# A change to a kernel

A Trainium2 kernel in raw Bass. Each change is traced through the code before it is run; then its result is given, and at the end why.

## The reference

~~~python
import numpy as np
import jax
import jax.numpy as jnp
def _softmax(x, axis=-1):
    return jax.nn.softmax(x, axis=axis)
def _gelu(x):
    return jax.nn.gelu(x, approximate=True)
def _silu(x):
    return jax.nn.silu(x)
def _sigmoid(x):
    return jax.nn.sigmoid(x)
def _layernorm(x, axis=-1, eps=1e-05):
    m = jnp.mean(x, axis=axis, keepdims=True)
    v = jnp.var(x, axis=axis, keepdims=True)
    return (x - m) / jnp.sqrt(v + eps)
def _scatter_add(tgt, idx, src, axis=0):
    return tgt.at[idx].add(src)
def _segment_sum(src, seg, n):
    return jax.ops.segment_sum(src, seg, n)
kernel_name = 'mk_decoder_postln_d1_seqx_r4_d40838'
def setup_inputs(seed: int=0):
    np.random.seed(seed)
    _w = jnp.asarray
    def _rec_inputs():
        import jax
        import jax.numpy as jnp
        _rk = jax.random.key(seed)
        x = -0.0003929 + 0.9999 * jax.random.normal(jax.random.fold_in(_rk, 1), (16, 128, 256), jnp.float32)
        _lenS = 128 - jax.random.randint(jax.random.fold_in(_rk, 7), (16,), 0, max(1, 128 // 4) + 1, jnp.int32)
        _lenS2 = 128 - jax.random.randint(jax.random.fold_in(_rk, 8), (16,), 0, max(1, 128 // 4) + 1, jnp.int32)
        _ctx_1024P = jax.random.normal(jax.random.fold_in(_rk, 11), (16, 16, 256), jnp.float32)
        _ctx_1024c = jax.random.dirichlet(jax.random.fold_in(_rk, 511), 0.3 * jnp.ones((16,), jnp.float32), (16, 128))
        _ctx_1024t = jnp.einsum('bsk,bkd->bsd', _ctx_1024c, _ctx_1024P)
        _ctx_1024t = _ctx_1024t * jax.lax.rsqrt(jnp.mean(jnp.square(_ctx_1024t)) + 1e-12) * 0.953939
        ctx_1024 = 2.81802e-05 + 1.00001 * (_ctx_1024t + 0.3 * jax.random.normal(jax.random.fold_in(_rk, 611), (16, 128, 256), jnp.float32))
        return (x, ctx_1024)
    x, ctx_1024 = _rec_inputs()
    def _L0_attn_setup():
        import jax, jax.numpy as jnp
        import numpy as np
        TWO_PI = 6.283185307179586
        key = jax.random.key(seed)
        k1, k2, k3, k4, k5, k6 = jax.random.split(key, 6)
        B, T, D = (2, 2048, 256)
        x = jax.random.normal(k1, (B, T, D), dtype=jnp.float32)
        s = 1.0 / np.sqrt(D)
        Wk = jax.random.uniform(k2, (D, D), jnp.float32, -s, s)
        Wv = jax.random.uniform(k3, (D, D), jnp.float32, -s, s)
        Wo = jax.random.uniform(k4, (D, D), jnp.float32, -s, s)
        freqs = jax.random.uniform(k5, (D,), jnp.float32, 0.0, TWO_PI)
        return {'x': x, 'Wk': Wk, 'Wv': Wv, 'Wo': Wo, 'freqs': freqs}
    _L0_attn_all = _L0_attn_setup()
    _L0_attn_in = {k: v for k, v in _L0_attn_all.items() if k in ('Wk', 'Wv', 'Wo', 'freqs')}
    del _L0_attn_all
    def _L0_xattn_setup():
        import jax, jax.numpy as jnp
        import numpy as np
        GAMMA = 0.96875
        def _decay_matrix(S):
            idx = jnp.arange(S, dtype=jnp.float32)
            dec = GAMMA ** (idx[:, None] - idx[None, :])
            return jnp.triu(dec).T
        key = jax.random.key(seed)
        kq, kk, kv = jax.random.split(key, 3)
        B, S, D = (8, 512, 256)
        Q = jax.random.normal(kq, (B, S, D), dtype=jnp.float32)
        K = jax.random.normal(kk, (B, S, D), dtype=jnp.float32)
        V = jax.random.normal(kv, (B, S, D), dtype=jnp.float32)
        return {'Q': Q, 'K': K, 'V': V}
    _L0_xattn_all = _L0_xattn_setup()
    _L0_xattn_in = {k: v for k, v in _L0_xattn_all.items() if k in ()}
    del _L0_xattn_all
    def _L0_ffn_setup():
        import jax, jax.numpy as jnp
        import numpy as np
        E = 8
        H = 256
        D = 256
        TOP_K = 2
        key = jax.random.key(seed)
        k0, k1, k2, k3 = jax.random.split(key, 4)
        x = jax.random.normal(k0, (1, 512, H), dtype=jnp.float32)
        router_w = jax.random.normal(k1, (E, H), dtype=jnp.float32) * (1.0 / np.sqrt(H))
        up_proj = jax.random.normal(k2, (E, H, 2 * D), dtype=jnp.float32) * (1.0 / np.sqrt(H))
        down_proj = jax.random.normal(k3, (E, D, H), dtype=jnp.float32) * (1.0 / np.sqrt(D))
        return {'x': x, 'router_w': router_w, 'up_proj': up_proj, 'down_proj': down_proj}
    _L0_ffn_all = _L0_ffn_setup()
    _L0_ffn_in = {k: v for k, v in _L0_ffn_all.items() if k in ('router_w', 'up_proj', 'down_proj')}
    del _L0_ffn_all
    return {'x': x, 'ctx_1024': ctx_1024, 'L0_attn_Wk': _L0_attn_in['Wk'], 'L0_attn_Wv': _L0_attn_in['Wv'], 'L0_attn_Wo': _L0_attn_in['Wo'], 'L0_attn_freqs': _L0_attn_in['freqs'], 'L0_ffn_router_w': _L0_ffn_in['router_w'], 'L0_ffn_up_proj': _L0_ffn_in['up_proj'], 'L0_ffn_down_proj': _L0_ffn_in['down_proj']}
def reference(x, ctx_1024, L0_attn_Wk, L0_attn_Wv, L0_attn_Wo, L0_attn_freqs, L0_ffn_router_w, L0_ffn_up_proj, L0_ffn_down_proj):
    import jax
    import jax.numpy as jnp
    def _L0_attn_ref(x, Wk, Wv, Wo, freqs):
        import jax, jax.numpy as jnp
        import numpy as np
        TWO_PI = 6.283185307179586
        B, T, C = x.shape
        k_real = x @ Wk.T
        v_real = x @ Wv.T
        v = v_real.astype(jnp.complex64)
        t = jnp.arange(T, dtype=jnp.float32)
        rotors = jnp.exp(1j * (t[:, None] * freqs[None, :])).astype(jnp.complex64)
        memory_trace = jnp.cumsum(v * rotors[None, :, :], axis=1)
        retrieved = jnp.real(memory_trace * jnp.conj(rotors)[None, :, :])
        return retrieved @ Wo.T
    def _L0_xattn_ref(Q, K, V):
        import jax, jax.numpy as jnp
        import numpy as np
        GAMMA = 0.96875
        def _decay_matrix(S):
            idx = jnp.arange(S, dtype=jnp.float32)
            dec = GAMMA ** (idx[:, None] - idx[None, :])
            return jnp.triu(dec).T
        B, S, d = Q.shape
        x = jnp.einsum('bsd,btd->bst', Q, K) / d ** 0.5
        Dm = _decay_matrix(S)
        Dm = Dm / jnp.sqrt(jnp.sum(Dm, axis=1))
        x = x * Dm
        v = jnp.maximum(jnp.abs(jnp.sum(x, axis=-1)), 1.0)
        x = x / v[:, None, :]
        return jnp.einsum('bst,btd->bsd', x, V)
    def _L0_ffn_ref(x, router_w, up_proj, down_proj):
        import jax, jax.numpy as jnp
        import numpy as np
        E = 8
        H = 256
        D = 256
        TOP_K = 2
        B, T, _ = x.shape
        xt = x.reshape(-1, H)
        N = xt.shape[0]
        logits = jnp.einsum('nh,eh->ne', xt, router_w)
        probs = jax.nn.softmax(logits, axis=-1)
        scores, expert_idx = jax.lax.top_k(probs, TOP_K)
        scores = scores / jnp.sum(scores, axis=-1, keepdims=True)
        gate = jnp.zeros((N, E), dtype=xt.dtype).at[jnp.arange(N)[:, None], expert_idx].add(scores)
        h = jnp.einsum('nh,ehd->end', xt, up_proj)
        hidden = jax.nn.silu(h[..., :D]) * h[..., D:]
        out_e = jnp.einsum('end,edh->enh', hidden, down_proj)
        out = jnp.einsum('ne,enh->nh', gate, out_e)
        return out.reshape(B, T, H)
    x = _layernorm(x + _L0_attn_ref(x, L0_attn_Wk, L0_attn_Wv, L0_attn_Wo, L0_attn_freqs), axis=-1)
    x = _layernorm(x + _L0_xattn_ref(x, ctx_1024, ctx_1024), axis=-1)
    x = _layernorm(x + _L0_ffn_ref(x, L0_ffn_router_w, L0_ffn_up_proj, L0_ffn_down_proj), axis=-1)
    return x
_drawn_inputs = setup_inputs
def setup_inputs(seed=0):
    import zlib
    import numpy as np
    out = dict(_drawn_inputs(seed))
    spreads = {}
    factors = {}
    for name, (base, spread) in spreads.items():
        noise = np.random.default_rng([zlib.crc32(name.encode()), seed]).standard_normal(out[name].shape)
        drawn = base * np.exp(spread * noise) if base else spread * noise
        out[name] = jnp.asarray(drawn.astype(out[name].dtype))
    for name, factor in factors.items():
        out[name] = (out[name] * factor).astype(out[name].dtype)
    return out
~~~

## The kernel

This version passes the check below. Parts that the changes do not touch are left out, as marked.

~~~python
from contextlib import ExitStack
import numpy as np
import concourse.bass as bass
from concourse import mybir
ALU = mybir.AluOpType
ACT = mybir.ActivationFunctionType
AX_X = mybir.AxisListType.X
F32 = mybir.dt.float32
F32R = mybir.dt.float32r
F16 = mybir.dt.float16
I32 = mybir.dt.int32
P = 128
B, T, D = 16, 128, 256
KC = D // P
PAIRS = B // 2
E, DH = 8, 256
TOPK = 2
N = B * T
TILES = (N * TOPK + E * (P - 1)) // P
EPS = 1e-5
GAMMA = 0.96875
MASKED = 1e30
SKIP = 4 * N
ROUND = 12582912.0
TWO_PI = 2.0 * np.pi
TURN_HI = 6.28125
TURN_MID = float(np.float32(np.round((TWO_PI - TURN_HI) * 2.0 ** 21) / 2.0 ** 21))
TURN_LO = float(np.float32(TWO_PI - TURN_HI - TURN_MID))
SIN_MAX = 3.1415925
DVE_ROWS, POOL_ROWS, ACT_ROWS = range(0, 11), range(11, 20), range(20, TOPK * B)
C_DECAY, C_TRI, C_IDENT, C_ONE, C_ROW = 0, P, 2 * P, 3 * P, 3 * P + 1
C_PREF = C_ROW + P
C_END = C_PREF + E
H_STRICT, H_ONES, H_ROW, H_CODE = 0, P, 2 * P, 3 * P
H_END = H_CODE + TOPK * B
W_UP, W_DOWN = 0, KC * 2 * DH
W_END = W_DOWN + KC * D
LATE = 4
FILL = ((0, 3, 2, 0, 0), (7, 4, 3, 5, 0), (15, 0, 0, 0, 3))
AHEAD = 3
RING = 3
UNROLL = 3 * RING
HALF = 63.5
def shape_constants():
    i = np.arange(P)
    decay = np.where(i[:, None] >= i[None, :], GAMMA ** (i[None, :] - i[:, None]).astype(np.float64), 0.0)
    decay = decay / np.sqrt(decay.sum(1))[None, :] / np.sqrt(D)
# ... lines 48 to 51 left out
    c[:, C_ONE] = 1.0
    c[:, C_ROW:C_ROW + P] = i[None, :]
    c[:, C_PREF:C_PREF + E] = E - np.arange(E)[None, :]
    h = np.zeros((P, H_END), np.float16)
    h[:, H_STRICT:H_STRICT + P] = i[:, None] < i[None, :]
    h[:, H_ONES:H_ONES + P] = 1.0
    h[:, H_ROW:H_ROW + P] = i[None, :]
    token = i[:, None] + P * np.arange(B)[None, :]
    h[:, H_CODE:H_CODE + TOPK * B] = np.concatenate([token + 1, -token - 1], axis=1)
    return c, h
def decoder_block(nc, x, xT, ctxt, ctxT, wvT, woT, freq, routerT, weights, consts, halves, out):
    with ExitStack() as scope:
        def sb(name, shape, dt=F32):
            return scope.enter_context(nc.sbuf_tensor(name, shape, dt))
        def ps(name, shape, dt=F32):
            return scope.enter_context(nc.psum_tensor(name, shape, dt))
        def sem(name):
            return scope.enter_context(nc.semaphore(name))
        const = sb("const", [P, C_END])
# ... lines 71 to 76 left out
        turns = sb("turns", [P, 2, D])
        rem = sb("rem", [P, 2, D])
        rotor = sb("rotor", [P, 2, 2, D])
        keep = sb("keep", [P, PAIRS * 2 * D])
        x2_keep = keep[:].rearrange("p (j n) -> p j n", n=2 * D)
        w_in = [keep[:, s * W_END:(s + 1) * W_END] for s in range(2)]
        x_in = [keep[:, 2 * W_END + s * 2 * D:2 * W_END + (s + 1) * 2 * D].rearrange("p (q d) -> p q d", q=2)
                for s in range(2)]
        space = sb("space", [P, PAIRS * TOPK * 2 * D])
        y_all = space[:].rearrange("p (j c n) -> p j c n", j=PAIRS, c=TOPK)
        taken = [8 * 2 * D]
        def part_of_space(words, dt=F32):
            taken[0] += words
            return space[:, taken[0] - words:taken[0]].bitcast(dt)
# ... lines 91 to 98 left out
        st1 = sb("st1", [P, 2, 6])
        mv1 = sb("mv1", [P, 2, 2])
        sd1 = sb("sd1", [P, 2])
        rs1 = sb("rs1", [P, 2])
# ... lines 103 to 110 left out
        st2 = sb("st2", [P, 2, 6])
        mv2 = sb("mv2", [P, 2, 2])
        sd2 = sb("sd2", [P, 2])
        rs2 = sb("rs2", [P, 2])
        x2 = [sb(f"x2_{s}", [P, 2, D]) for s in range(2)]
        x2T = sb("x2T", [P, 2, KC, T])
        logits = sb("logits", [P, B, E])
        eps = sb("eps", [P, 1])
# ... lines 119 to 122 left out
        xT_hi, xT_lo = parts[:, 0:2, :, :], parts[:, 2:4, :, :]
        wv_hi, wv_lo = (parts[:, n:n + 2, :, :].rearrange("p a b c -> p (a b c)").rearrange("p (k d) -> p k d", k=KC)
                        for n in (4, 6))
        shift = [sb(f"shift{s}", [P, 2]) for s in range(2)]
        st_pair, mv_pair, sd_pair, rs_pair = [st1, st2], [mv1, mv2], [sd1, sd2], [rs1, rs2]
        half = sb("half", [P, H_END], F16)
        masked = sb("masked", [P, B, E])
        seen = [logits, masked]
        shifted = sb("shifted", [P, TOPK, B])
        expd = sb("expd", [P, TOPK, B])
# ... lines 133 to 137 left out
        chosen = sb("chosen", [P, B + 1, E], F16)
        tsum = sb("tsum", [P, B])
        tinv = sb("tinv", [P, B])
        gate = sb("gate", [P, TOPK, B])
        need = sb("need", [P, E])
        upto = [sb(f"upto{n}", [P, 2 * E]) for n in range(4)]
        placed = sb("placed", [P, TOPK, B, E])
# ... lines 145 to 155 left out
        tile_hot = part_of_space(TOPK * B * TILES // 2, F16).rearrange("p (n r) -> p n r", r=TILES)
        code = sb("code", [P, TILES])
        coded = sb("coded", [P, TILES])
        token = sb("token", [P, TILES])
        second = sb("second", [P, TILES])
        padding = sb("padding", [P, TILES])
        past = angle[:].rearrange("p h d -> p (h d)")[:, 0:TILES * E].rearrange("p (t e) -> p t e", e=E)
        expert = sb("expert", [P, TILES])
        gather_idx = sb("gather_idx", [P, TILES], I32)
        scatter_idx = sb("scatter_idx", [P, TILES], I32)
        gather_now = [sb(f"gather_now{s}", [P, 1], I32) for s in range(RING)]
        scatter_now = [sb(f"scatter_now{s}", [P, 1], I32) for s in range(RING)]
        expert_idx = sb("expert_idx", [P, TILES], I32)
        xs = [turns[:, 0, :], turns[:, 1, :], rem[:, 0, :]]
        xs_hi, xs_lo, hid_hi, hid_lo = ([parts[:, RING * n + s, :, :] for s in range(RING)] for n in range(4))
        silu, hid = cs[:, 0, :], cs[:, 1, :]
        ys = [x1T[:, 0, :, :].rearrange("p k t -> p (k t)"), x1T[:, 1, :, :].rearrange("p k t -> p (k t)"), x2T[:, 0, :, :].rearrange("p k t -> p (k t)")]
        x2_dram = nc.dram_tensor("x2_dram", (N, D), F32, kind="Internal").ap()
        y_dram = nc.dram_tensor("y_dram", (TOPK * N, D), F32, kind="Internal").ap()
        x2_pairs = x2_dram.rearrange("(j q t) d -> j t q d", q=2, t=T)
        y_pairs = y_dram.rearrange("(c j q t) d -> c j t q d", c=TOPK, q=2, t=T)
        p_v = ps("p_v", [P, 2, D])
        p_c = ps("p_c", [P, 2, 2, D])
        p_y = ps("p_y", [P, 2, D])
# ... lines 180 to 192 left out
        p_down = [p_s[:, 0:D], p_a[:, 0, :], p_r[:, 0:D]]
# ... lines 194 to 198 left out
        carried = sem("carried")
        w_ok = [sem(f"w_ok{s}") for s in range(2)]
        hi_ok, lo_ok = sem("hi_ok"), sem("lo_ok")
        gate_ok, row_no_ok, row_hot2_ok = sem("gate_ok"), sem("row_no_ok"), sem("row_hot2_ok")
        off_ok, row_hot3_ok = sem("off_ok"), sem("row_hot3_ok")
        route, shift_ok, exp_ok, chosen_ok, place_ok = (sem(n) for n in (
            "route", "shift_ok", "exp_ok", "chosen_ok", "place_ok"))
        row_hot_ok, tile_hot_ok, inv_ok, index_ok, x2_saved = (sem(n) for n in (
            "row_hot_ok", "tile_hot_ok", "inv_ok", "index_ok", "x2_saved"))
# ... lines 208 to 210 left out
        ht_ok, hhi_ok, hlo_ok, down_ok, ys_ok = (sem(n) for n in (
            "ht_ok", "hhi_ok", "hlo_ok", "down_ok", "ys_ok"))
        gather_now_ok, scatter_now_ok = sem("gather_now_ok"), sem("scatter_now_ok")
        put_ok = [sem(f"put_ok{s}") for s in range(RING)]
        x2_back = sem("x2_back")
        y_back = [sem(f"y_back{j}") for j in range(PAIRS)]
        y_in_ok = sem("y_in_ok")
        weighed_ok, sum0_ok, r3_ok, st3_ok, mv3_ok, sd3_ok, rs3_ok, shift3_ok, res_ok = (sem(n) for n in (
            "weighed_ok", "sum0_ok", "r3_ok", "st3_ok", "mv3_ok", "sd3_ok", "rs3_ok", "shift3_ok", "res_ok"))
        out_ok = sem("out_ok")
        x_ok = [sem(f"x_ok{s}") for s in range(2)]
        xT_ok = [sem(f"xT_ok{s}") for s in range(2)]
# ... lines 223 to 238 left out
        x2_out = [sem(f"x2_out{s}") for s in range(2)]
        def pipeline(engine, step, first=-1):
            def fixed(i):
                step(i, i % 2, lambda k: 0 <= i + k < PAIRS)
            for i in range(first, 2):
                fixed(i)
            with engine.Fori(1, PAIRS // 2 - 1) as half:
                step(2 * half, 0, lambda k: True)
                step(2 * half + 1, 1, lambda k: True)
            for i in range(PAIRS - 2, PAIRS + 2):
                fixed(i)
        def y_pair(i, c):
            return y_all[:, bass.ds(i, 1), c, :].rearrange("p a (q d) -> p (a q) d", q=2)
        def tile_pipeline(engine, step):
            def fixed(k):
                step(k, lambda d: ((k + d) % RING, (k + d) // RING), lambda d: 0 <= k + d < TILES)
            for k in range(-1, 2 * RING):
                fixed(k)
            last = RING * (TILES // RING - 2)
            with engine.Fori(0, (last - 2 * RING) // UNROLL) as trip:
                for u in range(2 * RING, 2 * RING + UNROLL):
                    step(UNROLL * trip + u, lambda d: ((u + d) % RING, UNROLL // RING * trip + (u + d) // RING),
                         lambda d: True)
            for k in range(last, TILES + 2):
                fixed(k)
        block = scope.enter_context(nc.Block())
        @block.sync
        def _(sp):
# ... lines 267 to 269 left out
            def load(tile, src, ok, j, s):
                sp.dma_start(flat(tile[s]), src[bass.ds(j, 1), :, :].rearrange("a p n -> p (a n)")).then_inc(ok[s], 16)
            def step(i, s, has):
# ... lines 273 to 278 left out
                if has(1):
# ... lines 280 to 282 left out
                    if has(-1):
                        sp.wait_ge(lo_ok, i)
                    load(w_in, weights, w_ok, i + 1, 1 - s)
                if has(-2):
                    sp.wait_ge(x2_ok, i - 1)
                    sp.dma_start(x2_pairs[bass.ds(i - 2, 1), :, :, :].rearrange("a t q d -> t (a q) d"),
                                 x2[s][:]).then_inc(x2_out[s], 16)
                if has(1):
                    if has(-1):
                        sp.wait_ge(sc_ok, i)
                    load(cT_in, ctxT, cT_ok, i + 1, 1 - s)
                    if has(-1):
                        sp.wait_ge(cs_ok, i)
                    load(c_in, ctxt, c_ok, i + 1, 1 - s)
                if has(-2):
                    sp.wait_ge(x2_out[s], 8 * (i - s))
                    sp.sem_inc(x2_free, 1)
            sp.sem_inc(x2_free, 2)
            sp.dma_start(freqs[:], freq).then_inc(freq_in, 16)
            load(xT_in, xT, xT_ok, 0, 0)
            sp.dma_start(wv[:], wvT).then_inc(wv_in, 16)
            sp.dma_start(const[:], consts).then_inc(const_in, 16)
            sp.dma_start(wo[:], woT).then_inc(proj_in, 16)
            step(-1, 1, lambda k: k in (1, 2))
            sp.dma_start(wr[:], routerT).then_inc(router_in, 16)
            sp.dma_start(half[:], halves).then_inc(half_in, 16)
            pipeline(sp, step, 0)
            sp.sem_inc(x2_saved, 1)
            sp.dma_start(x2_keep.rearrange("p j n -> p (j n)").rearrange("p (j q d) -> p (j q) d", q=2, d=D),
                         x2_dram.rearrange("(j t) d -> t j d", t=T)).then_inc(x2_back, 16)
            for s in range(RING):
                sp.wait_ge(put_ok[s], 16 * (TILES // RING))
            def load_rows(j):
                for c in range(TOPK):
                    sp.dma_start(y_all[:, j, c, :].rearrange("p (q d) -> p q d", q=2), y_pairs[c, j]).then_inc(
                        y_back[j], 16)
            for j in range(AHEAD):
                load_rows(j)
            for j in range(PAIRS):
                sp.wait_ge(y_back[j], 32)
                sp.sem_inc(y_in_ok, 1)
                if j + AHEAD < PAIRS:
                    load_rows(j + AHEAD)
            for j in range(PAIRS):
                sp.wait_ge(res_ok, j + 1)
                sp.dma_start(out[j], y_all[:, j, 1, :]).then_inc(out_ok, 16)
            sp.wait_ge(out_ok, 16 * PAIRS)
        @block.tensor
        def _(pe):
# ... lines 332 to 511 left out
        def _(dve):
# ... lines 513 to 565 left out
            def link(ins):
                links[0] += 1
                ins.then_inc(route, 1)
                dve.wait_ge(route, links[0])
# ... lines 570 to 657 left out
                                         ALU.is_equal))
            codes = half[:, H_CODE:H_CODE + TOPK * B].unsqueeze(2).to_broadcast([P, TOPK * B, TILES])
            nc.vector.tensor_tensor(tile_hot, tile_is, codes, ALU.mult).then_inc(tile_hot_ok, 1)
            dve.wait_ge(row_no_ok, 1)
            for n in DVE_ROWS:
                nc.vector.tensor_scalar(row_hot[:, n, :], half[:, H_ROW:H_ROW + P], row_no[:, n:n + 1], None,
                                        ALU.is_equal).then_inc(row_hot_ok, 1)
            dve.wait_ge(inv_ok, 1)
            link(nc.vector.tensor_copy(code[:], p_inv))
# ... lines 667 to 671 left out
                                         upto[3][:, E:].unsqueeze(1).to_broadcast([P, TILES, E]), ALU.is_ge))
            link(nc.vector.tensor_reduce(expert[:], past, AX_X, ALU.add))
            nc.vector.tensor_scalar(expert_idx[:], expert[:], float(E - 1), float(W_END), ALU.min, ALU.mult).then_inc(index_ok, 1)
            nc.vector.tensor_scalar(token[:], coded[:], -1.0, 0.0, ALU.add, ALU.max).then_inc(index_ok, 1)
            nc.vector.tensor_scalar(second[:], code[:], 0.0, float(N), ALU.is_lt, ALU.mult).then_inc(index_ok, 1)
            nc.vector.tensor_scalar(padding[:], code[:], 0.0, float(SKIP), ALU.is_equal, ALU.mult).then_inc(index_ok, 1)
            dve.wait_ge(index_ok, 4)
            link(nc.vector.tensor_tensor(coded[:], token[:], second[:], ALU.add))
            link(nc.vector.tensor_tensor(scatter_idx[:], coded[:], padding[:], ALU.add))
            dve.wait_ge(exp_ok, 1)
            link(nc.vector.tensor_tensor(tsum[:], expd[:, 0, :], expd[:, 1, :], ALU.add))
            link(nc.vector.reciprocal(tinv[:], tsum[:]))
            nc.vector.tensor_tensor(gate[:], expd[:], tinv[:].unsqueeze(1).to_broadcast([P, TOPK, B]), ALU.mult).then_inc(gate_ok, 1)
            def tile(k, at, has):
                if has(1):
                    s, _ = at(1)
                    dve.wait_ge(xhi_ok, k + 2)
                    nc.vector.tensor_tensor(xs_lo[s], p_xt, xs_hi[s].bitcast(F32), ALU.subtract).then_inc(xlo_ok, 1)
                if has(4):
                    s, _ = at(1)
                    nc.vector.tensor_copy(gather_now[s][:], gather_idx[:, bass.ds(k + 4, 1)]).then_inc(gather_now_ok, 1)
                if has(0):
                    s, _ = at(0)
# ... lines 695 to 699 left out
                if has(-1):
                    s, _ = at(-1)
                    dve.wait_ge(hhi_ok, k)
                    nc.vector.tensor_tensor(hid_lo[s], p_ht, hid_hi[s].bitcast(F32), ALU.subtract).then_inc(hlo_ok, 1)
                if has(-2):
                    s, _ = at(-2)
                    if has(-5):
                        dve.wait_ge(put_ok[s], 16 * at(-2)[1])
                    nc.vector.tensor_copy(scatter_now[s][:], scatter_idx[:, bass.ds(k - 2, 1)]).then_inc(scatter_now_ok, 1)
            tile_pipeline(dve, tile)
            def finish(i, s, has):
                if has(0):
                    dve.wait_ge(sum0_ok, i + 1)
                    for q in range(2):
                        last = nc.vector.scalar_tensor_tensor(
                            y_pair(i, 0)[:, q, :], y_pair(i, 1)[:, q, :], gate[:, 1, bass.ds(2 * i + q, 1)],
                            y_pair(i, 0)[:, q, :], ALU.mult, ALU.add)
                    last.then_inc(r3_ok, 1)
                if has(-1):
                    dve.wait_ge(sd3_ok, i)
                    nc.vector.reciprocal(rs_pair[1 - s][:], sd_pair[1 - s][:]).then_inc(rs3_ok, 1)
                if has(0):
                    dve.wait_ge(r3_ok, i + 1)
                    dve.sem_inc(carried, 1)
                    for q in range(2):
                        nc.vector.bn_stats(st_pair[s][:, q, :], y_pair(i, 0)[:, q, :]).then_inc(st3_ok, 1)
                if has(-1):
                    dve.wait_ge(rs3_ok, i)
                    nc.vector.scalar_tensor_tensor(shift[1 - s][:], mv_pair[1 - s][:, :, 0], -1.0, rs_pair[1 - s][:],
                                                   ALU.mult, ALU.mult).then_inc(shift3_ok, 1)
                if has(0):
                    dve.wait_ge(st3_ok, 2 * i + 2)
                    dve.sem_inc(carried, 1)
                    for q in range(2):
                        nc.vector.bn_aggr(mv_pair[s][:, q, :], st_pair[s][:, q, :]).then_inc(mv3_ok, 1)
            pipeline(dve, finish, 0)
        @block.scalar
        def _(act):
            act.wait_ge(wv_in, 16)
            nc.scalar.activation(wv_hi, wv[:], ACT.Copy).then_inc(wvhi_ok, 1)
            for h in range(2):
                if h == 1:
                    act.wait_ge(xT_ok[1], 16)
                    nc.scalar.activation(xT_hi, xT_in[1], ACT.Copy).then_inc(xThi_ok, 1)
                act.wait_ge(sine_ok, h + 1)
                nc.scalar.activation(rotor[:, h, 1, :], angle[:, h, :], ACT.Sin).then_inc(rotor_ok, 1)
# ... lines 746 to 748 left out
            def step(i, s, has):
                if has(-1):
                    act.wait_ge(mv1_ok, 2 * i)
                    nc.scalar.activation(sd1[:], mv1[:, :, 1], ACT.Sqrt, bias=eps[:]).then_inc(sd1_ok, 1)
                    act.wait_ge(t1_ok, i)
                    nc.scalar.activation(x1T[:], p_t[:], ACT.Copy).then_inc(x1T_ok, 1)
                if has(-2):
                    act.wait_ge(mv2_ok, 2 * i - 2)
                    nc.scalar.activation(sd2[:], mv2[:, :, 1], ACT.Sqrt, bias=eps[:]).then_inc(sd2_ok, 1)
                if has(-1):
                    act.wait_ge(sum_ok, i)
                    nc.scalar.activation(vabs[:], rowsum, ACT.Abs).then_inc(vabs_ok, 1)
                if has(2) and has(0):
                    act.wait_ge(xT_ok[s], 8 * (i - s) + 32)
                    act.wait_ge(v_ok, i + 2)
                    nc.scalar.activation(xT_hi, xT_in[s], ACT.Copy).then_inc(xThi_ok, 1)
                if has(0):
                    act.wait_ge(w_ok[s], 8 * (i - s) + 16)
                    nc.scalar.activation(w_hi[:, bass.ds(i, 1), :].rearrange("p a n -> p (a n)"), w_in[s],
                                         ACT.Copy).then_inc(hi_ok, 1)
                if has(-2):
                    act.wait_ge(t2_ok, i - 1)
                    nc.scalar.activation(x2T[:], p_t[:], ACT.Copy).then_inc(x2T_ok, 1)
                    act.wait_ge(lg_ok, i - 1)
                    nc.scalar.activation(logits[:, bass.ds(2 * (i - 2), 2), :], plog, ACT.Copy).then_inc(logits_ok, 1)
# ... lines 774 to 785 left out
            def tile(k, at, has):
# ... lines 787 to 797 left out
                if has(-1):
                    s, _ = at(-1)
                    act.wait_ge(ht_ok, k)
                    if has(-4):
                        act.wait_ge(down_ok, k - 3)
                    nc.scalar.activation(hid_hi[s], p_ht, ACT.Copy).then_inc(hhi_ok, 1)
                if has(-2):
                    s, used = at(-2)
                    act.wait_ge(down_ok, k - 1)
                    if has(-5):
                        act.wait_ge(put_ok[s], 16 * used)
                    nc.scalar.activation(ys[s], p_down[s], ACT.Copy).then_inc(ys_ok, 1)
            tile_pipeline(act, tile)
            act.wait_ge(gate_ok, 1)
            nc.scalar.activation(unused[:], eps[:], ACT.Sqrt)
            def weigh(j):
                act.wait_ge(y_in_ok, j + 1)
                for q in range(2):
                    nc.scalar.activation(y_pair(j, 0)[:, q, :], y_pair(j, 0)[:, q, :], ACT.Copy,
                                         scale=gate[:, 0, bass.ds(2 * j + q, 1)]).then_inc(weighed_ok, 1)
            def finish(i, s, has):
                if isinstance(i, int) and i == -1:
                    weigh(0)
                if has(2):
                    weigh(i + 2)
                if has(0):
                    act.wait_ge(mv3_ok, 2 * i + 2)
                    nc.scalar.activation(sd_pair[s][:], mv_pair[s][:, :, 1], ACT.Sqrt, bias=eps[:]).then_inc(sd3_ok, 1)
                if has(-1):
                    act.wait_ge(shift3_ok, i)
                    for q in range(2):
                        last = nc.scalar.activation(y_pair(i - 1, 1)[:, q, :], y_pair(i - 1, 0)[:, q, :], ACT.Identity,
                                                    scale=rs_pair[1 - s][:, q:q + 1], bias=shift[1 - s][:, q:q + 1])
                    last.then_inc(res_ok, 1)
            pipeline(act, finish)
        @block.gpsimd
        def _(pool):
            nc.gpsimd.memset(key[:], 0.0).then_inc(zeros_ok, 1)
            pool.wait_ge(wvhi_ok, 1)
            nc.gpsimd.tensor_tensor(wv_lo, wv[:], wv_hi.bitcast(F32), ALU.subtract).then_inc(wvlo_ok, 1)
            def step(i, s, has):
                if has(0):
                    pool.wait_ge(back_ok, i + 1)
                    if has(-1):
                        pool.wait_ge(y_ok, i)
                    nc.gpsimd.tensor_tensor(got, back[:, :, 0, :].rearrange("p q (k t) -> p q k t", k=KC),
                                            back[:, :, 1, :].rearrange("p q (k t) -> p q k t", k=KC), ALU.add).then_inc(got_ok, 1)
                if has(-1):
                    pool.wait_ge(c_ok[1 - s], 8 * (i - 1 - (1 - s)) + 16)
                    pool.wait_ge(vinv_ok, i)
                    if has(-2):
                        pool.wait_ge(av_ok, i - 1)
                    for q in range(2):
                        last = nc.gpsimd.tensor_tensor(cs[:, q, :], c_in[1 - s][:, q, :], vinv[:, q:q + 1].to_broadcast([P, D]), ALU.mult)
                    last.then_inc(cs_ok, 1)
                if has(2):
                    pool.wait_ge(xThi_ok, i + 2)
                    nc.gpsimd.tensor_tensor(xT_lo, xT_in[s], xT_hi.bitcast(F32), ALU.subtract).then_inc(xTlo_ok, 1)
                if has(0):
                    pool.wait_ge(hi_ok, i + 1)
                    nc.gpsimd.tensor_tensor(w_lo[:, bass.ds(i, 1), :].rearrange("p a n -> p (a n)"), w_in[s],
                                            w_hi[:, bass.ds(i, 1), :].rearrange("p a n -> p (a n)").bitcast(F32),
                                            ALU.subtract).then_inc(lo_ok, 1)
            pipeline(pool, step)
            pool.wait_ge(half_in, 16)
            pool.wait_ge(row_no_ok, 1)
            for n in POOL_ROWS:
                nc.gpsimd.tensor_scalar(row_hot[:, n, :], half[:, H_ROW:H_ROW + P], row_no[:, n:n + 1], None,
                                        ALU.is_equal).then_inc(row_hot2_ok, 1)
            def gather(s):
                nc.gpsimd.indirect_dma_start(xs[s], None, x2_dram,
                                             bass.IndirectOffsetOnAxis(ap=gather_now[s][:], axis=0)).then_inc(xs_ok[s], 16)
            pool.wait_ge(x2_saved, 1)
            for k in range(RING):
                pool.wait_ge(gather_now_ok, k + 1)
                gather(k)
            def tile(k, at, has):
                if has(4):
                    s, _ = at(1)
                    pool.wait_ge(gather_now_ok, k + 5)
                    pool.sem_inc(carried, 1)
                    gather(s)
                if has(-2):
                    s, _ = at(-2)
                    pool.wait_ge(scatter_now_ok, k - 1)
                    pool.wait_ge(ys_ok, k - 1)
                    pool.sem_inc(carried, 1)
                    nc.gpsimd.indirect_dma_start(
                        y_dram, bass.IndirectOffsetOnAxis(ap=scatter_now[s][:], axis=0),
                        ys[s], None, bounds_check=TOPK * N - 1, oob_is_err=False).then_inc(put_ok[s], 16)
            tile_pipeline(pool, tile)
            pool.wait_ge(x2_back, 16)
            def finish(i, s, has):
                if has(1):
                    pool.wait_ge(weighed_ok, 2 * i + 4)
                    nc.gpsimd.tensor_tensor(y_pair(i + 1, 0), y_pair(i + 1, 0),
                                            x2_keep[:, bass.ds(i + 1, 1), :].rearrange("p a (q d) -> p (a q) d", q=2),
                                            ALU.add).then_inc(sum0_ok, 1)
            pipeline(pool, finish)
def kernel(**inputs):
    import numpy as _np
    import concourse.bacc as _bacc
# ... lines 900 to 924 left out
    args = {k: nc.dram_tensor(f"in_{k}", v.shape, _mybir.dt.from_np(v.dtype), kind="ExternalInput").ap()
            for k, v in arrays.items()}
    out = nc.dram_tensor("out_0", (PAIRS, P, 2 * D), _mybir.dt.float32, kind="ExternalOutput").ap()
# ... lines 928 to 932 left out
~~~

## The check

Each version is built for the chip and then run in the instruction-level simulator with its race detector on. The run must end, and the outputs must be finite and agree with the reference within bounds. A version can fail by a data race, a semaphore race, a deadlock, NaN or inf, wrong values, a read of memory that it has not written, or a refusal by the build. The simulator fills memory that was never written with NaN and refuses most reads of bytes that still belong to an earlier tile.

## Change 1, to the kernel above

~~~diff
--- before.py
+++ after.py
@@ -20,7 +20,8 @@
 EPS = 1e-5
 GAMMA = 0.96875
 MASKED = 1e30
-SKIP = 4 * N
+ROW = D + TOPK
+FIRST = 2.0
 ROUND = 12582912.0
 TWO_PI = 2.0 * np.pi
 TURN_HI = 6.28125
@@ -30,17 +31,18 @@
 DVE_ROWS, POOL_ROWS, ACT_ROWS = range(0, 11), range(11, 20), range(20, TOPK * B)
 C_DECAY, C_TRI, C_IDENT, C_ONE, C_ROW = 0, P, 2 * P, 3 * P, 3 * P + 1
 C_PREF = C_ROW + P
-C_END = C_PREF + E
+C_SPARE = C_PREF + E
+C_END = C_SPARE + 1
 H_STRICT, H_ONES, H_ROW, H_CODE = 0, P, 2 * P, 3 * P
 H_END = H_CODE + TOPK * B
 W_UP, W_DOWN = 0, KC * 2 * DH
 W_END = W_DOWN + KC * D
 LATE = 4
 FILL = ((0, 3, 2, 0, 0), (7, 4, 3, 5, 0), (15, 0, 0, 0, 3))
-AHEAD = 3
 RING = 3
 UNROLL = 3 * RING
 HALF = 63.5
+SPACE = 8 * 2 * D + 2 * KC * T + TOPK * B * P // 2 + TOPK * B * TILES
 def shape_constants():
     i = np.arange(P)
     decay = np.where(i[:, None] >= i[None, :], GAMMA ** (i[None, :] - i[:, None]).astype(np.float64), 0.0)
@@ -52,6 +54,7 @@
     c[:, C_ONE] = 1.0
     c[:, C_ROW:C_ROW + P] = i[None, :]
     c[:, C_PREF:C_PREF + E] = E - np.arange(E)[None, :]
+    c[:, C_SPARE] = N + 1 + i
     h = np.zeros((P, H_END), np.float16)
     h[:, H_STRICT:H_STRICT + P] = i[:, None] < i[None, :]
     h[:, H_ONES:H_ONES + P] = 1.0
@@ -78,12 +81,11 @@
         rem = sb("rem", [P, 2, D])
         rotor = sb("rotor", [P, 2, 2, D])
         keep = sb("keep", [P, PAIRS * 2 * D])
-        x2_keep = keep[:].rearrange("p (j n) -> p j n", n=2 * D)
+        sums = keep[:].rearrange("p (j q d) -> p j q d", q=2, d=D)
         w_in = [keep[:, s * W_END:(s + 1) * W_END] for s in range(2)]
         x_in = [keep[:, 2 * W_END + s * 2 * D:2 * W_END + (s + 1) * 2 * D].rearrange("p (q d) -> p q d", q=2)
                 for s in range(2)]
-        space = sb("space", [P, PAIRS * TOPK * 2 * D])
-        y_all = space[:].rearrange("p (j c n) -> p j c n", j=PAIRS, c=TOPK)
+        space = sb("space", [P, SPACE])
         taken = [8 * 2 * D]
         def part_of_space(words, dt=F32):
             taken[0] += words
@@ -123,8 +125,11 @@
         xT_hi, xT_lo = parts[:, 0:2, :, :], parts[:, 2:4, :, :]
         wv_hi, wv_lo = (parts[:, n:n + 2, :, :].rearrange("p a b c -> p (a b c)").rearrange("p (k d) -> p k d", k=KC)
                         for n in (4, 6))
-        shift = [sb(f"shift{s}", [P, 2]) for s in range(2)]
-        st_pair, mv_pair, sd_pair, rs_pair = [st1, st2], [mv1, mv2], [sd1, sd2], [rs1, rs2]
+        st3 = sb("st3", [P, PAIRS, 2, 6])
+        mv3 = sb("mv3", [P, PAIRS, 2, 2])
+        sd3 = sb("sd3", [P, PAIRS, 2])
+        rs3 = sb("rs3", [P, PAIRS, 2])
+        shift3 = sb("shift3", [P, PAIRS])
         half = sb("half", [P, H_END], F16)
         masked = sb("masked", [P, B, E])
         seen = [logits, masked]
@@ -138,7 +143,8 @@
         chosen = sb("chosen", [P, B + 1, E], F16)
         tsum = sb("tsum", [P, B])
         tinv = sb("tinv", [P, B])
-        gate = sb("gate", [P, TOPK, B])
+        gate = sb("gate", [P, B, TOPK])
+        gate_at = sb("gate_at", [P, TILES])
         need = sb("need", [P, E])
         upto = [sb(f"upto{n}", [P, 2 * E]) for n in range(4)]
         placed = sb("placed", [P, TOPK, B, E])
@@ -156,8 +162,7 @@
         tile_hot = part_of_space(TOPK * B * TILES // 2, F16).rearrange("p (n r) -> p n r", r=TILES)
         code = sb("code", [P, TILES])
         coded = sb("coded", [P, TILES])
-        token = sb("token", [P, TILES])
-        second = sb("second", [P, TILES])
+        first_pick = sb("first_pick", [P, TILES])
         padding = sb("padding", [P, TILES])
         past = angle[:].rearrange("p h d -> p (h d)")[:, 0:TILES * E].rearrange("p (t e) -> p t e", e=E)
         expert = sb("expert", [P, TILES])
@@ -166,14 +171,15 @@
         gather_now = [sb(f"gather_now{s}", [P, 1], I32) for s in range(RING)]
         scatter_now = [sb(f"scatter_now{s}", [P, 1], I32) for s in range(RING)]
         expert_idx = sb("expert_idx", [P, TILES], I32)
-        xs = [turns[:, 0, :], turns[:, 1, :], rem[:, 0, :]]
+        xs = [sb(f"xs{s}", [P, ROW]) for s in range(RING)]
         xs_hi, xs_lo, hid_hi, hid_lo = ([parts[:, RING * n + s, :, :] for s in range(RING)] for n in range(4))
         silu, hid = cs[:, 0, :], cs[:, 1, :]
         ys = [x1T[:, 0, :, :].rearrange("p k t -> p (k t)"), x1T[:, 1, :, :].rearrange("p k t -> p (k t)"), x2T[:, 0, :, :].rearrange("p k t -> p (k t)")]
-        x2_dram = nc.dram_tensor("x2_dram", (N, D), F32, kind="Internal").ap()
-        y_dram = nc.dram_tensor("y_dram", (TOPK * N, D), F32, kind="Internal").ap()
-        x2_pairs = x2_dram.rearrange("(j q t) d -> j t q d", q=2, t=T)
-        y_pairs = y_dram.rearrange("(c j q t) d -> c j t q d", c=TOPK, q=2, t=T)
+        x2_dram = nc.dram_tensor("x2_dram", (N, ROW), F32, kind="Internal").ap()
+        sum_dram = nc.dram_tensor("sum_dram", (N + P, D), F32, kind="Internal").ap()
+        x2_pairs = x2_dram.rearrange("(j q t) d -> j t q d", q=2, t=T)[:, :, :, 0:D]
+        gate_rows = x2_dram.rearrange("(b t) d -> t b d", t=T)[:, :, D:D + TOPK]
+        sum_pairs = sum_dram[0:N, :].rearrange("(j q t) d -> j t q d", q=2, t=T)
         p_v = ps("p_v", [P, 2, D])
         p_c = ps("p_c", [P, 2, 2, D])
         p_y = ps("p_y", [P, 2, D])
@@ -212,11 +218,10 @@
             "ht_ok", "hhi_ok", "hlo_ok", "down_ok", "ys_ok"))
         gather_now_ok, scatter_now_ok = sem("gather_now_ok"), sem("scatter_now_ok")
         put_ok = [sem(f"put_ok{s}") for s in range(RING)]
-        x2_back = sem("x2_back")
-        y_back = [sem(f"y_back{j}") for j in range(PAIRS)]
-        y_in_ok = sem("y_in_ok")
-        weighed_ok, sum0_ok, r3_ok, st3_ok, mv3_ok, sd3_ok, rs3_ok, shift3_ok, res_ok = (sem(n) for n in (
-            "weighed_ok", "sum0_ok", "r3_ok", "st3_ok", "mv3_ok", "sd3_ok", "rs3_ok", "shift3_ok", "res_ok"))
+        gates_saved, gate_at_ok = sem("gates_saved"), sem("gate_at_ok")
+        sum_back = [sem(f"sum_back{j}") for j in range(PAIRS)]
+        st3_ok, mv3_ok, sd3_ok, rs3_ok, shift3_ok, res_ok, res2_ok = (sem(n) for n in (
+            "st3_ok", "mv3_ok", "sd3_ok", "rs3_ok", "shift3_ok", "res_ok", "res2_ok"))
         out_ok = sem("out_ok")
         x_ok = [sem(f"x_ok{s}") for s in range(2)]
         xT_ok = [sem(f"xT_ok{s}") for s in range(2)]
@@ -247,8 +252,6 @@
                 step(2 * half + 1, 1, lambda k: True)
             for i in range(PAIRS - 2, PAIRS + 2):
                 fixed(i)
-        def y_pair(i, c):
-            return y_all[:, bass.ds(i, 1), c, :].rearrange("p a (q d) -> p (a q) d", q=2)
         def tile_pipeline(engine, step):
             def fixed(k):
                 step(k, lambda d: ((k + d) % RING, (k + d) // RING), lambda d: 0 <= k + d < TILES)
@@ -287,6 +290,8 @@
                     sp.wait_ge(x2_ok, i - 1)
                     sp.dma_start(x2_pairs[bass.ds(i - 2, 1), :, :, :].rearrange("a t q d -> t (a q) d"),
                                  x2[s][:]).then_inc(x2_out[s], 16)
+                    sp.dma_start(sum_pairs[bass.ds(i - 2, 1), :, :, :].rearrange("a t q d -> t (a q) d"),
+                                 x2[s][:]).then_inc(x2_out[s], 16)
                 if has(1):
                     if has(-1):
                         sp.wait_ge(sc_ok, i)
@@ -295,7 +300,7 @@
                         sp.wait_ge(cs_ok, i)
                     load(c_in, ctxt, c_ok, i + 1, 1 - s)
                 if has(-2):
-                    sp.wait_ge(x2_out[s], 8 * (i - s))
+                    sp.wait_ge(x2_out[s], 16 * (i - s))
                     sp.sem_inc(x2_free, 1)
             sp.sem_inc(x2_free, 2)
             sp.dma_start(freqs[:], freq).then_inc(freq_in, 16)
@@ -308,24 +313,16 @@
             sp.dma_start(half[:], halves).then_inc(half_in, 16)
             pipeline(sp, step, 0)
             sp.sem_inc(x2_saved, 1)
-            sp.dma_start(x2_keep.rearrange("p j n -> p (j n)").rearrange("p (j q d) -> p (j q) d", q=2, d=D),
-                         x2_dram.rearrange("(j t) d -> t j d", t=T)).then_inc(x2_back, 16)
+            sp.wait_ge(gate_ok, 1)
+            sp.dma_start(gate_rows, gate[:]).then_inc(gates_saved, 16)
             for s in range(RING):
                 sp.wait_ge(put_ok[s], 16 * (TILES // RING))
-            def load_rows(j):
-                for c in range(TOPK):
-                    sp.dma_start(y_all[:, j, c, :].rearrange("p (q d) -> p q d", q=2), y_pairs[c, j]).then_inc(
-                        y_back[j], 16)
-            for j in range(AHEAD):
-                load_rows(j)
             for j in range(PAIRS):
-                sp.wait_ge(y_back[j], 32)
-                sp.sem_inc(y_in_ok, 1)
-                if j + AHEAD < PAIRS:
-                    load_rows(j + AHEAD)
+                sp.dma_start(sums[:, j, :, :], sum_pairs[j]).then_inc(sum_back[j], 16)
             for j in range(PAIRS):
                 sp.wait_ge(res_ok, j + 1)
-                sp.dma_start(out[j], y_all[:, j, 1, :]).then_inc(out_ok, 16)
+                sp.wait_ge(res2_ok, j + 1)
+                sp.dma_start(out[j], sums[:, j, :, :].rearrange("p q d -> p (q d)")).then_inc(out_ok, 16)
             sp.wait_ge(out_ok, 16 * PAIRS)
         @block.tensor
         def _(pe):
@@ -658,6 +655,11 @@
                                          ALU.is_equal))
             codes = half[:, H_CODE:H_CODE + TOPK * B].unsqueeze(2).to_broadcast([P, TOPK * B, TILES])
             nc.vector.tensor_tensor(tile_hot, tile_is, codes, ALU.mult).then_inc(tile_hot_ok, 1)
+            dve.wait_ge(exp_ok, 1)
+            link(nc.vector.tensor_tensor(tsum[:], expd[:, 0, :], expd[:, 1, :], ALU.add))
+            link(nc.vector.reciprocal(tinv[:], tsum[:]))
+            nc.vector.tensor_tensor(gate[:], expd[:].rearrange("p c b -> p b c"),
+                                    tinv[:].unsqueeze(2).to_broadcast([P, B, TOPK]), ALU.mult).then_inc(gate_ok, 1)
             dve.wait_ge(row_no_ok, 1)
             for n in DVE_ROWS:
                 nc.vector.tensor_scalar(row_hot[:, n, :], half[:, H_ROW:H_ROW + P], row_no[:, n:n + 1], None,
@@ -672,21 +674,18 @@
                                          upto[3][:, E:].unsqueeze(1).to_broadcast([P, TILES, E]), ALU.is_ge))
             link(nc.vector.tensor_reduce(expert[:], past, AX_X, ALU.add))
             nc.vector.tensor_scalar(expert_idx[:], expert[:], float(E - 1), float(W_END), ALU.min, ALU.mult).then_inc(index_ok, 1)
-            nc.vector.tensor_scalar(token[:], coded[:], -1.0, 0.0, ALU.add, ALU.max).then_inc(index_ok, 1)
-            nc.vector.tensor_scalar(second[:], code[:], 0.0, float(N), ALU.is_lt, ALU.mult).then_inc(index_ok, 1)
-            nc.vector.tensor_scalar(padding[:], code[:], 0.0, float(SKIP), ALU.is_equal, ALU.mult).then_inc(index_ok, 1)
-            dve.wait_ge(index_ok, 4)
-            link(nc.vector.tensor_tensor(coded[:], token[:], second[:], ALU.add))
-            link(nc.vector.tensor_tensor(scatter_idx[:], coded[:], padding[:], ALU.add))
-            dve.wait_ge(exp_ok, 1)
-            link(nc.vector.tensor_tensor(tsum[:], expd[:, 0, :], expd[:, 1, :], ALU.add))
-            link(nc.vector.reciprocal(tinv[:], tsum[:]))
-            nc.vector.tensor_tensor(gate[:], expd[:], tinv[:].unsqueeze(1).to_broadcast([P, TOPK, B]), ALU.mult).then_inc(gate_ok, 1)
+            nc.vector.tensor_scalar(first_pick[:], code[:], 0.0, FIRST, ALU.is_ge, ALU.mult).then_inc(index_ok, 1)
+            nc.vector.tensor_scalar(padding[:], code[:], 0.0, const[:, C_SPARE:C_SPARE + 1], ALU.is_equal,
+                                    ALU.mult).then_inc(index_ok, 1)
+            dve.wait_ge(index_ok, 3)
+            link(nc.vector.scalar_tensor_tensor(scatter_idx[:], coded[:], -1.0, padding[:], ALU.add, ALU.add))
             def tile(k, at, has):
                 if has(1):
                     s, _ = at(1)
                     dve.wait_ge(xhi_ok, k + 2)
                     nc.vector.tensor_tensor(xs_lo[s], p_xt, xs_hi[s].bitcast(F32), ALU.subtract).then_inc(xlo_ok, 1)
+                    nc.vector.tensor_scalar(gate_at[:, bass.ds(k + 1, 1)], first_pick[:, bass.ds(k + 1, 1)],
+                                            xs[s][:, D + 1:D + 2], xs[s][:, D:D + 1], ALU.max, ALU.min).then_inc(gate_at_ok, 1)
                 if has(4):
                     s, _ = at(1)
                     nc.vector.tensor_copy(gather_now[s][:], gather_idx[:, bass.ds(k + 4, 1)]).then_inc(gather_now_ok, 1)
@@ -707,32 +706,22 @@
                         dve.wait_ge(put_ok[s], 16 * at(-2)[1])
                     nc.vector.tensor_copy(scatter_now[s][:], scatter_idx[:, bass.ds(k - 2, 1)]).then_inc(scatter_now_ok, 1)
             tile_pipeline(dve, tile)
-            def finish(i, s, has):
-                if has(0):
-                    dve.wait_ge(sum0_ok, i + 1)
-                    for q in range(2):
-                        last = nc.vector.scalar_tensor_tensor(
-                            y_pair(i, 0)[:, q, :], y_pair(i, 1)[:, q, :], gate[:, 1, bass.ds(2 * i + q, 1)],
-                            y_pair(i, 0)[:, q, :], ALU.mult, ALU.add)
-                    last.then_inc(r3_ok, 1)
-                if has(-1):
-                    dve.wait_ge(sd3_ok, i)
-                    nc.vector.reciprocal(rs_pair[1 - s][:], sd_pair[1 - s][:]).then_inc(rs3_ok, 1)
-                if has(0):
-                    dve.wait_ge(r3_ok, i + 1)
-                    dve.sem_inc(carried, 1)
-                    for q in range(2):
-                        nc.vector.bn_stats(st_pair[s][:, q, :], y_pair(i, 0)[:, q, :]).then_inc(st3_ok, 1)
-                if has(-1):
-                    dve.wait_ge(rs3_ok, i)
-                    nc.vector.scalar_tensor_tensor(shift[1 - s][:], mv_pair[1 - s][:, :, 0], -1.0, rs_pair[1 - s][:],
+            for j in range(PAIRS + 1):
+                if j < PAIRS:
+                    dve.wait_ge(sum_back[j], 16)
+                    for q in range(2):
+                        nc.vector.bn_stats(st3[:, j, q, :], sums[:, j, q, :]).then_inc(st3_ok, 1)
+                if j > 0:
+                    dve.wait_ge(sd3_ok, j)
+                    nc.vector.reciprocal(rs3[:, j - 1, :], sd3[:, j - 1, :]).then_inc(rs3_ok, 1)
+                if j < PAIRS:
+                    dve.wait_ge(st3_ok, 2 * j + 2)
+                    for q in range(2):
+                        nc.vector.bn_aggr(mv3[:, j, q, :], st3[:, j, q, :]).then_inc(mv3_ok, 1)
+                if j > 0:
+                    dve.wait_ge(rs3_ok, j)
+                    nc.vector.scalar_tensor_tensor(shift3[:, j - 1:j], mv3[:, j - 1, 0, 0:1], -1.0, rs3[:, j - 1, 0:1],
                                                    ALU.mult, ALU.mult).then_inc(shift3_ok, 1)
-                if has(0):
-                    dve.wait_ge(st3_ok, 2 * i + 2)
-                    dve.sem_inc(carried, 1)
-                    for q in range(2):
-                        nc.vector.bn_aggr(mv_pair[s][:, q, :], st_pair[s][:, q, :]).then_inc(mv3_ok, 1)
-            pipeline(dve, finish, 0)
         @block.scalar
         def _(act):
             act.wait_ge(wv_in, 16)
@@ -806,30 +795,18 @@
                     act.wait_ge(down_ok, k - 1)
                     if has(-5):
                         act.wait_ge(put_ok[s], 16 * used)
-                    nc.scalar.activation(ys[s], p_down[s], ACT.Copy).then_inc(ys_ok, 1)
+                    act.wait_ge(gate_at_ok, k - 1)
+                    nc.scalar.activation(ys[s], p_down[s], ACT.Copy, scale=gate_at[:, bass.ds(k - 2, 1)]).then_inc(ys_ok, 1)
             tile_pipeline(act, tile)
-            act.wait_ge(gate_ok, 1)
             nc.scalar.activation(unused[:], eps[:], ACT.Sqrt)
-            def weigh(j):
-                act.wait_ge(y_in_ok, j + 1)
-                for q in range(2):
-                    nc.scalar.activation(y_pair(j, 0)[:, q, :], y_pair(j, 0)[:, q, :], ACT.Copy,
-                                         scale=gate[:, 0, bass.ds(2 * j + q, 1)]).then_inc(weighed_ok, 1)
-            def finish(i, s, has):
-                if isinstance(i, int) and i == -1:
-                    weigh(0)
-                if has(2):
-                    weigh(i + 2)
-                if has(0):
-                    act.wait_ge(mv3_ok, 2 * i + 2)
-                    nc.scalar.activation(sd_pair[s][:], mv_pair[s][:, :, 1], ACT.Sqrt, bias=eps[:]).then_inc(sd3_ok, 1)
-                if has(-1):
-                    act.wait_ge(shift3_ok, i)
-                    for q in range(2):
-                        last = nc.scalar.activation(y_pair(i - 1, 1)[:, q, :], y_pair(i - 1, 0)[:, q, :], ACT.Identity,
-                                                    scale=rs_pair[1 - s][:, q:q + 1], bias=shift[1 - s][:, q:q + 1])
-                    last.then_inc(res_ok, 1)
-            pipeline(act, finish)
+            for j in range(PAIRS + 1):
+                if j < PAIRS:
+                    act.wait_ge(mv3_ok, 2 * j + 2)
+                    nc.scalar.activation(sd3[:, j, :], mv3[:, j, :, 1], ACT.Sqrt, bias=eps[:]).then_inc(sd3_ok, 1)
+                if j > 0:
+                    act.wait_ge(shift3_ok, j)
+                    nc.scalar.activation(sums[:, j - 1, 0, :], sums[:, j - 1, 0, :], ACT.Identity,
+                                         scale=rs3[:, j - 1, 0:1], bias=shift3[:, j - 1:j]).then_inc(res_ok, 1)
         @block.gpsimd
         def _(pool):
             nc.gpsimd.memset(key[:], 0.0).then_inc(zeros_ok, 1)
@@ -865,9 +842,10 @@
                 nc.gpsimd.tensor_scalar(row_hot[:, n, :], half[:, H_ROW:H_ROW + P], row_no[:, n:n + 1], None,
                                         ALU.is_equal).then_inc(row_hot2_ok, 1)
             def gather(s):
-                nc.gpsimd.indirect_dma_start(xs[s], None, x2_dram,
+                nc.gpsimd.indirect_dma_start(xs[s][:], None, x2_dram,
                                              bass.IndirectOffsetOnAxis(ap=gather_now[s][:], axis=0)).then_inc(xs_ok[s], 16)
             pool.wait_ge(x2_saved, 1)
+            pool.wait_ge(gates_saved, 16)
             for k in range(RING):
                 pool.wait_ge(gather_now_ok, k + 1)
                 gather(k)
@@ -881,19 +859,18 @@
                     s, _ = at(-2)
                     pool.wait_ge(scatter_now_ok, k - 1)
                     pool.wait_ge(ys_ok, k - 1)
+                    if has(-3):
+                        s_before, used_before = at(-3)
+                        pool.wait_ge(put_ok[s_before], 16 * used_before + 16)
                     pool.sem_inc(carried, 1)
                     nc.gpsimd.indirect_dma_start(
-                        y_dram, bass.IndirectOffsetOnAxis(ap=scatter_now[s][:], axis=0),
-                        ys[s], None, bounds_check=TOPK * N - 1, oob_is_err=False).then_inc(put_ok[s], 16)
+                        sum_dram, bass.IndirectOffsetOnAxis(ap=scatter_now[s][:], axis=0),
+                        ys[s], None, compute_op=ALU.add).then_inc(put_ok[s], 16)
             tile_pipeline(pool, tile)
-            pool.wait_ge(x2_back, 16)
-            def finish(i, s, has):
-                if has(1):
-                    pool.wait_ge(weighed_ok, 2 * i + 4)
-                    nc.gpsimd.tensor_tensor(y_pair(i + 1, 0), y_pair(i + 1, 0),
-                                            x2_keep[:, bass.ds(i + 1, 1), :].rearrange("p a (q d) -> p (a q) d", q=2),
-                                            ALU.add).then_inc(sum0_ok, 1)
-            pipeline(pool, finish)
+            for j in range(PAIRS):
+                pool.wait_ge(rs3_ok, j + 1)
+                nc.gpsimd.tensor_scalar(sums[:, j, 1, :], sums[:, j, 1, :], mv3[:, j, 1, 0:1], rs3[:, j, 1:2],
+                                        ALU.subtract, ALU.mult).then_inc(res2_ok, 1)
 def kernel(**inputs):
     import numpy as _np
     import concourse.bacc as _bacc
~~~

### Trace

1. Hunks in order.
 - Constants: `SKIP` and `AHEAD` go; `ROW = 258`, `FIRST`, `C_SPARE` and `SPACE` come.
 - Buffers: `sums` replaces `x2_keep` over `keep`; `space` shrinks; `st3`..`shift3` become per pair; `gate` becomes [P, B, 2]; `gate_at` and `first_pick` are new; `xs` gets its own tensors of 258 words.
 - DRAM: `x2_dram` becomes (2048, 258); `y_dram` becomes `sum_dram` (2048+128, 256).
 - Semaphores: `gates_saved`, `gate_at_ok`, `sum_back`, `res2_ok` come; `x2_back`, `y_back`, `y_in_ok`, `weighed_ok`, `sum0_ok`, `r3_ok` go.
 - Sync: a second x2 store, a gate store, then loads of sums.
 - Vector: gates move earlier, new index arithmetic, `gate_at` per tile, a new finish.
 - Scalar: a scale on `ys`, a new finish.
 - GpSimd: wider gather, accumulating scatter in series, a new finish.

2. Space. `SPACE` = 4096 + 512 + 2048 + 1248 = 7904 words against 8192. The last two terms match F16 `row_hot` (32·128/2) and two F16 tile arrays (2·32·39/2). Lines 91 to 98 and 145 to 154 are partly left out. The new `xs` adds 3096 bytes and the statistics about 1 KiB, while `space` gives back 1152. The total cannot be formed.

3. x2 stores. Two DMAs now increment `x2_out[s]` by 16 each. For i = 2, s = 0 the wait is 16·2 = 32; for i = 3, s = 1 it is 32; for i = 9, s = 1 it is 128 after four pairs of stores. Each wait is the full count of both stores. `x2_saved` follows the last waits, so every x2 row and every one of the first 2048 sum rows has landed.

4. Gate store. Does anything cycle? Vector waits `exp_ok`, whose inputs lie earlier as far as printed (lines 570 to 657 and 774 to 785 are left out). It then increments `gate_ok`, Sync stores columns 256 and 257, and GpSimd waits `gates_saved` at 16 before the first gather. The first three `gather_now` copies lie in lines 667 to 671 or nearby, and depend on no gather. The chain runs one way, and the gathered 258-word rows are wholly written.

5. Index arithmetic. `wait_ge(index_ok, 3)` matches `expert_idx`, `first_pick` and `padding`. Whether the tensor engine waits for more than one of those is left out. For a real slot coded = token + 1, so scatter_idx = token for either pick. For padding code = 0, so scatter_idx = -1 + 2049 + i = 2048 + i, at most 2175, inside `sum_dram`. `C_SPARE` is filled by `c[:, C_SPARE] = N + 1 + i`. The assignment of `coded` is left out, but the old `token` formula fits an absolute value.

6. Duplicate targets. The Trainium skill (DMA page) says repeated indices within one accumulating DMA lose all but one addend. A tile serves one expert, and a token picks an expert once; padding rows differ by partition. Indices are unique within a tile.

7. Accumulates of consecutive tiles. The same page says an accumulate's destination must be protected by waiting for the earlier DMA's semaphore. For k = 3 the scatter is tile 1, and the wait is `put_ok[0]` at 16·0 + 16. For k = 10 it is tile 8, and tile 7 has slot 1, use 2, so the wait is 48. For k = 40 it is tile 38, and tile 37 has slot 1, use 12, so 208. In the loop `used_before` is an expression in `trip` and gives the same numbers. At k = 2 `has(-3)` is false, and tile 0 needs only the x2 stores.

8. What does the accumulate read? `compute_op=ALU.add` reads its destination row before writing it; the skill says so. Rows 0..2047 come from `sum_dram[0:N, :]` in step 3. Who writes rows 2048..2175? The name `sum_dram` is new, so no unchanged line can write it. The printed writers are `sum_pairs`, which stops at N, and the scatter itself. No memset or store covers the spare rows.

9. Are the spare rows always touched? TILES = 5112 // 128 = 39, which gives 4992 slots for 4096 picks, so 896 slots are padding on every input. Each is sent to 2048 + i. The first such scatter adds to a row never written, which the simulator has filled with NaN. The former code sent padding beyond `bounds_check` with `oob_is_err=False`, so nothing was read or written there; that guard goes with the hunk. The later loads take only `sum_pairs`, so NaN stays out of `out`, but the read of unwritten DRAM itself happens.

10. `gate_at`. For a first pick max(2, g1) = 2, and min with g0 gives g0. For a second pick max(0, g1) = g1, and min with g0 gives g1, provided g0 is the larger. The read of `xs[s]` follows `xhi_ok` at k + 2, hence the gather. The next gather into that slot waits `gather_now_ok` at k + 5, incremented by a later Vector instruction on a strict FIFO queue. The scalar engine waits `gate_at_ok` at k - 1 for tile k - 2: k = 2 needs 1, k = 40 needs 39. All are SBUF F32 `[P, 1]` operands, legal there.

11. Finish. Sync waits 16·13 on each `put_ok`, then loads eight pairs, each with its own semaphore. Vector at j = 0 makes stats and aggregates after `st3_ok` 2; at j = 1 the reciprocal after `sd3_ok` 1, then shift after `rs3_ok` 1. Scalar takes sqrt 1 at `mv3_ok` 4 before normalising pair 0, and of Scalar's signals in the finish Vector's j = 1 aggregate needs only `sd3_ok` 1, so no cycle. At j = 8 only the closing halves run.

12. GpSimd rewrites half q = 1 after `rs3_ok` j + 1, Scalar half q = 0 after `shift3_ok`. Both follow `bn_stats` through `sd3_ok`. The store waits both results. Halves are disjoint. (x - m)·rs matches the layernorm.

13. Weighing. Orders, counts and arithmetic close in the printed lines. The one place left open is the accumulation onto rows 2048..2175 of `sum_dram`, certain on every schedule because padding always exists. Its data reaches no output, so much turns on whether the simulator objects to the old destination value of an accumulating DMA. The forecast is a failure at that first padded scatter as a read of unwritten memory, with NaN on the way as the nearest alternative.

Verdict before the run: it reads memory that it has not written, or goes out of bounds (chance of passing: 40 in 100).

### Result

The version passed the check. It also gave the right result on a Trainium2 chip.

## Why change 1 passed

A near version produced NaN or inf:

~~~text
NonfiniteError: x2_dram has 768 nan elements, 2.272727272727273% of the runs that the gather moves
~~~

From that version to this one:

~~~diff
--- before.py
+++ after.py
@@ -21,5 +21,5 @@
 GAMMA = 0.96875
 MASKED = 1e30
-ROW = D + 8
+ROW = D + TOPK
 FIRST = 2.0
 ROUND = 12582912.0
~~~

The place most easily broken is the widened gather. `xs[s]` is now [P, `ROW`], and `gather` moves whole rows of `x2_dram`, so every column must have been stored first. `x2_pairs` stores columns 0 to 255, and `gate_rows`, cut as `D:D + TOPK`, stores 256 and 257. With `ROW = D + TOPK` that is all 258. `pool.wait_ge(x2_saved, 1)` and `pool.wait_ge(gates_saved, 16)` put both stores before the first gather.

The near version had `ROW = D + 8`, so rows of 264 words with columns 258 to 263 stored by nobody. Its message fits exactly: 6/264 is 2.2727…%, and 768 is 128 rows times 6, one tile's gather. Nothing printed reads those six words afterwards; the gather itself was stopped. The deciding rule is in the message: what a gather moves must be finite.

The accumulation onto rows 2048 to 2175 of `sum_dram` starts from unwritten data, yet the run passed. `sum_pairs` takes only `sum_dram[0:N, :]`, so those rows reach no output. Real rows start from the second x2 store, and `put_ok[s_before]` separates consecutive accumulates, as the skill's DMA page demands.

The trace in hindsight. Steps 8 and 9 traced the spare rows correctly, but step 9's "the read of unwritten DRAM itself happens" became a failure in step 13 on an untested assumption: that the check treats the old destination of an accumulating DMA like the source of a read. The passing run shows it did not stop there. The printed slice `sum_dram[0:N, :]` in `sum_pairs` already showed the spare rows to be a dump that no load touches; step 9 noted this and gave it too little weight.

Step 4 did close the decisive risk, but only in the clause "the gathered 258-word rows are wholly written", without adding 256 stored columns and 2 gate columns against `ROW`. Step 2's "about 1 KiB" for the statistics is loose: 96 + 32 + 16 + 16 + 8 = 168 words, 672 bytes. The one fault that the trace named, the unwritten spare rows, is present in the passing version and is harmless to its outputs.

To carry over. When a change widens the row that a gather moves, add up the columns each store writes and compare the sum with the row width, then find the waits that put those stores before the gather. For a dump region that only an accumulating scatter touches, check whether any later load takes it.
